# A change to a kernel

A Trainium2 kernel in raw Bass. Each change is traced through the code before it is run; then its result is given, and at the end why.

## The inputs

From the reference program:

~~~python
kernel_name = 'mk_cond_resid_d4_seqx_r4_8e9143'
~~~

The reference program's inputs, by name, type and shape:

~~~text
x: float32 [16, 256, 256]
itok_B_0_7: int32 [16]
condB_zX: float32 [16]
condB_zY: float32 [16]
condB_zR: float32 [16]
fside_BxSxS_0: float32 [16, 256, 256]
itok_B_18_1004: int32 [16]
itok_B_0_2: int32 [16]
L0_cond_weight: float32 [8, 256, 256]
L0_cond_bias: float32 [8, 256]
L2_cond_Wq: float32 [256, 256]
L2_cond_bq: float32 [256]
L2_cond_Wk: float32 [256, 256]
L2_cond_bk: float32 [256]
L2_cond_Wv: float32 [256, 256]
L2_cond_bv: float32 [256]
L2_cond_Wo: float32 [256, 256]
L2_cond_bo: float32 [256]
L2_cond_b_prev: float32 [1, 1, 256]
L2_cond_b_self: float32 [1, 1, 256]
L3_cond_wi: float32 [5, 256, 1024]
L3_cond_wo: float32 [5, 1024, 256]
L3_cond_swi: float32 [2, 256, 1024]
L3_cond_swo: float32 [2, 1024, 256]
L3_cond_g1: float32 [768, 256]
L3_cond_g2: float32 [256, 3]
~~~

## The kernel

This version passes the check below. Parts that the changes do not touch are left out, as marked.

~~~python
from contextlib import ExitStack
import numpy as np
import concourse.bass as bass
from concourse import mybir
ALU = mybir.AluOpType
ACT = mybir.ActivationFunctionType
F32 = mybir.dt.float32
F32R = mybir.dt.float32r
BF16 = mybir.dt.bfloat16
F16 = mybir.dt.float16
I32 = mybir.dt.int32
AX_X = mybir.AxisListType.X
P = 128
B = 16
S = 256
D = 256
C = D // P
H = 16
DH = D // H
SCALE = 1.0 / DH ** 0.5
HALF = H // 2
F = 1024
FC = F // P
NE = 3
CHOSEN = 2
# ... lines 26 to 35 stand in the diff
NU = len(USES)
assert NU % 2 == 0
# ... lines 38 to 49 stand in the diff
DVE_LATER = {"H2": "S1", "H3": "S5", "H4": "S9", "H5": "S13", "H6": "mT", "aT": "relu"}
AFTER = {name: rest.split() for name, rest in STEP}
FRONT = ATTENTION[FIRST_HALF:] + EARLY + ATTENTION[:FIRST_HALF]
# ... lines 53 to 57 left out
LAGS = (EARLY + ATTENTION[:FIRST_HALF] + ["x_parts", "w_parts", "s_parts", "x1_parts", "x2_parts", "react", "self"],
        ATTENTION[FIRST_HALF:] + ["half", "norm", "pvend", "att", "aT", "wo", "x3_parts"]
        + [x for stage in ATTENTION[:FIRST_HALF] for x in AFTER.get(stage, []) if x not in ("sum", "self", "store")])
# ... lines 61 to 67 stand in the diff
    for name in names:
        if not isinstance(i, int) or 0 <= i - LAG[name] < B:
            yield name, i - LAG[name]
NPROB = 3
BEHIND = 3
DVE_PARTS = [h for h in range(H) if h % 2]
# ... lines 74 to 80 stand in the diff
        return
    eng.wait_ge(sem, value)
def build(nc, x, side, seq_len, subject, label, z, w0, b0, wqkvo, vecs, wi, wo, swi, swo,
          g1, g2, consts, iota, out):
    with ExitStack() as ctx:
        def sb(name, shape, dt=F32):
            return ctx.enter_context(nc.sbuf_tensor(name, shape, dt))
        def bank(name):
            return ctx.enter_context(nc.psum_tensor(name, [P, 512], F32))
        def sem(name):
            return ctx.enter_context(nc.semaphore(name))
# ... lines 92 to 94 left out
        lin_hi = sb("lin_hi", [P, 4, C * D], F32R)
        lin_lo = sb("lin_lo", [P, 4, C * D], F32R)
        gate1 = sb("gate1", [P, NE * C, D])
# ... lines 98 to 104 stand in the diff
        len_f = sb("len_f", [B, 1])
        subject_sb = sb("subject_sb", [1, B], I32)
        label_sb = sb("label_sb", [1, B], I32)
# ... lines 108 to 111 left out
        z_sb = sb("z_sb", [P, 3])
        z_neg = sb("z_neg", [P, 1])
        z_mid = sb("z_mid", [P, 1])
        x1T = sb("x1T", [P, C, S])
        att = sb("att", [P, C, D])
        ak_hi = sb("ak_hi", [P, C, S], F32R)
        ak_lo = sb("ak_lo", [P, C, S], F32R)
        x_hi = sb("x_hi", [P, C, S], F32R)
        x_lo = sb("x_lo", [P, C, S], F32R)
        s_hi = sb("s_hi", [P, C, S], F32R)
        s_lo = sb("s_lo", [P, C, S], F32R)
        p_hi = sb("p_hi", [P, C, S], F32R)
        p_lo = sb("p_lo", [P, C, S], F32R)
        ksT = sb("ksT", [P, C, S])
        react = sb("react", [P, C, S])
        beside = sb("beside", [P, C, S])
        v_rest = beside
        q_full = sb("q_full", [P, C, S])
        x2b = sb("x2b", [P, C, S])
# ... lines 131 to 150 stand in the diff
        gate_h = sb("gate_h", [P, C, P])
        gate_s = sb("gate_s", [P, 12])
# ... lines 153 to 159 stand in the diff
        out_bank = [bank("out0"), bank("out1")]
        choice_in = sem("choice_in")
        consts_in = sem("consts_in")
        gate_in = sem("gate_in")
        lin_in = sem("lin_in")
        consts_set = sem("consts_set")
        bias_done = sem("bias_done")
        mask_set = sem("mask_set")
        rows_set = sem("rows_set")
# ... lines 169 to 174 left out
        raw_in = sem("raw_in")
        shared_in = [sem("shared_even_in"), sem("shared_odd_in")]
# ... lines 177 to 183 stand in the diff
        x1_split = sem("x1_split")
        beside_done = sem("beside_done")
# ... lines 186 to 188 left out
        q_split = sem("q_split")
# ... lines 190 to 194 left out
        q_placed = sem("q_placed")
        k_placed = sem("k_placed")
        mask_placed = sem("mask_placed")
        max_placed = sem("max_placed")
# ... lines 199 to 233 left out
        stored = sem("stored")
# ... lines 235 to 237 left out
        def front_psum(name):
            return front_bank[USE[name] % 2]
        def chunked(t):
            return t[:, :].rearrange("p (c t) -> p c t", c=C)
        def wait_filled(eng, i, name):
            wait(eng, filled, NU, i, USE[name] + 1)
        def wait_freed_dve(eng, i, name):
            wait(eng, freed_dve, len(DVE_ORDER), i, DVE_ORDER.index(name) + 1)
        def wait_freed_act(eng, i, name):
            wait(eng, freed_act, len(ACT_ORDER), i, ACT_ORDER.index(name) + 1)
# ... lines 248 to 261 left out
        def _(sp):
# ... lines 263 to 268 left out
            def load_w0(who):
                sp.dma_start(w0_raw[:, :, :], w0[bass.ds(who, 1)].rearrange("o (k p) f -> p (o k) f", p=P)).then_inc(w0_in, 16)
            def load_small(b, who):
                sp.dma_start(b0_sb[:, :], b0[bass.ds(who, 1)].rearrange("o p c -> (o p) c")).then_inc(small_in, 16)
                sp.dma_start(z_sb[:, :], z[bass.ds(b, 1)].to_broadcast([P, 3])).then_inc(small_in, 16)
            def load_wi(kind):
                sp.dma_start(raw[:, :].rearrange("p (k f) -> p k f", k=C),
                             wi[bass.ds(kind, 1)].rearrange("o (k p) f -> p (o k) f", p=P)).then_inc(raw_in, 16)
            def load_wo(kind):
                sp.dma_start(raw[:, :].rearrange("p (f d) -> p f d", d=D),
                             wo[bass.ds(kind, 1)].rearrange("o (f p) d -> p (o f) d", p=P)).then_inc(raw_in, 16)
            def load_shared(n):
                e, half, (_, at) = n // 4, n % 2, shared_piece(n)
                if n % 4 < 2:
                    sp.dma_start(raw[:, at], swi[e, half * P:(half + 1) * P]).then_inc(shared_in[half], 16)
                else:
# ... lines 285 to 328 stand in the diff
                    load_wi(kind)
                elif name == "wo_load":
                    kind = chooser(label_sb, i, wo.shape[0])
                    wait(sp, w_split, PARTS, i, SHARED + 1)
                    load_wo(kind)
                elif name == "store":
                    wait(sp, mixed, 1, i, 1)
                    sp.dma_start(out[bass.ds(i, 1)].rearrange("o (c p) t -> p (o c) t", p=P), e_out[:, CHOSEN, :, :]).then_inc(stored, 16)
# ... lines 337 to 340 left out
            load_small(0, chooser(subject_sb, 0, w0.shape[0]))
            load_s(0)
            sp.dma_start(vec[:, :, :], vecs).then_inc(consts_in, 16)
# ... lines 344 to 357 stand in the diff
            sp.wait_ge(lin_split, 4)
            load_shared(1)
            sp.dma_start(gate1[:, :, :], g1.rearrange("(k p) f -> p k f", p=P)).then_inc(gate_in, 16)
            sp.dma_start(gate2[:, :, :], g2.rearrange("(k p) f -> p k f", p=P)).then_inc(gate_in, 16)
            sp.wait_ge(choice_in, 32)
            sp.wait_ge(stored, 16)
            sp.wait_ge(rows_set, 2)
# ... lines 365 to 383 left out
        def _(pe):
# ... lines 385 to 415 left out
            def attend(i, h):
# ... lines 417 to 419 left out
                for t in range(C):
                    if h == HALF:
                        wait(pe, pv_freed, 2 * C, i, t + 1)
                    acc = pv_bank[t][:, (h % HALF) * VW:(h % HALF + 1) * VW]
                    for k in range(C):
                        at = k * S + t * P
# ... lines 426 to 429 left out
            def front(name, i):
# ... lines 431 to 442 left out
                psum = open_bank(i, name)
                if name == "x1":
# ... lines 445 to 464 stand in the diff
                    wait(pe, x2_split, 1, i, 1)
                    last = feature_major(psum, linear(1), x_hi, x_lo)
                elif name == "vp":
                    last = token_major(psum, linear(2), x_hi, x_lo)
                elif name[0] == "S":
                    h = int(name[1:])
                    if h == 0:
# ... lines 472 to 481 stand in the diff
                        last = nc.tensor.transpose(psum[0:H, t * P:(t + 1) * P], s_max[:, t, :], ident[:, :])
# ... lines 483 to 493 stand in the diff
            def hidden(s, j):
                e = s // STEPS
                (hi, _), (lo, _) = expert_w(exp_hi, e), expert_w(exp_lo, e)
                if s == 0:
# ... lines 498 to 500 left out
                    pe.wait_ge(rows_set, 4)
# ... lines 502 to 506 left out
                for f in range(2):
                    at = (2 * (s % STEPS) + f) * P
# ... lines 509 to 527 left out
            def rest(name, j):
# ... lines 529 to 549 left out
            def bias_products():
                pe.wait_ge(lin_in, 64)
                pe.wait_ge(consts_in, 16 * 6)
                for c in range(C):
                    for k in range(C):
                        at = k * D + c * P
                        nc.tensor.matmul(pv_bank[0][:, c:c + 1], raw[:, at:at + P], vec[:, k, B_SELF:B_SELF + 1],
                                         start=(k == 0), stop=(k == C - 1))
                for c in range(C):
                    for k in range(C):
                        at = C * D + k * D + c * P
                        last = nc.tensor.matmul(pv_bank[0][:, 2 + 2 * c:4 + 2 * c], raw[:, at:at + P],
# ... lines 562 to 571 stand in the diff
                elif name == "vs":
                    pe.wait_ge(lin_split, 4)
# ... lines 574 to 586 left out
            for i in range(LAST, B + 2):
                for name, seq in in_turn(i):
# ... lines 589 to 610 stand in the diff
                    nc.scalar.activation(s_hi[:, :, :], s_raw[:, :, :], ACT.Copy).then_inc(in_hi, 1)
                elif name == "react":
                    wait_freed_dve(act, i, "x1")
                    nc.scalar.activation(react[:, :, :], x1T[:, :, :], ACT.Identity, bias=z_mid[:, :], scale=z_neg[:, :]
                                         ).then_inc(react_done, 1)
                elif name == "ks":
                    wait_filled(act, i, name)
                    psum = chunked(front_psum(name))
# ... lines 619 to 624 stand in the diff
                    psum = chunked(front_psum(name))
                    for c in range(C):
# ... lines 627 to 633 stand in the diff
                elif name == "x2_parts":
# ... lines 635 to 641 stand in the diff
                elif name == "vp":
                    wait_filled(act, i, name)
                    psum = chunked(front_psum(name))
# ... lines 645 to 650 left out
                elif name[0] == "E":
# ... lines 652 to 657 left out
                    if h not in DVE_PARTS:
                        if h >= NPROB:
                            wait(act, pv_done, H, i, h - NPROB + 1)
                        last = nc.scalar.activation(prob_hi[:, h % NPROB, :], psum[:, :], ACT.Exp, scale=SCALE)
                    last.then_inc(freed_act, 1)
            def shared_hi_part(n):
                to, at = shared_piece(n)
                act.wait_ge(shared_in[n % 2], 16 * (n // 2 + 1))
                nc.scalar.activation(exp_hi[:, n // 4, to], raw[:, at], ACT.Copy).then_inc(shared_hi, 1)
            def chosen_hi_part(first, last, loaded, j):
                wait(act, raw_in, 32, j, 16 * loaded)
                at = first % (C * F)
                nc.scalar.activation(exp_hi[:, CHOSEN, first:last], raw[:, at:at + last - first], ACT.Copy).then_inc(chosen_hi, 1)
            def keep_output(e, j):
                wait(act, step_done, LSTEPS, j, (e + 1) * STEPS)
                if e == 0:
                    wait(act, stored, 16, j, 16)
                for c in range(C):
                    last = nc.scalar.activation(e_out[:, e, c, :], out_bank[c][:, 0:S], ACT.Copy)
                last.then_inc(e_out_done, 1)
# ... lines 678 to 684 stand in the diff
                    last.then_inc(att_hi_done, 1)
                elif name == "wi_part":
# ... lines 687 to 701 left out
                elif name == "x3_parts":
                    wait(act, x3_done, 1, j, 1)
                    nc.scalar.activation(x3_hi[:, :, :], x3T[:, :, :], ACT.Copy).then_inc(x3_hi_done, 1)
                elif name == "sum":
                    wait(act, gate_set, 1, j, 1)
                    for e in (0, 1):
                        n = 9 + (e + 1) % NE
                        nc.scalar.activation(e_out[:, e, :, :], e_out[:, e, :, :], ACT.Copy, scale=gate_s[:, n:n + 1]).then_inc(scaled, 1)
            def stage(name, seq):
                if name in USE or name in ("x_parts", "w_parts", "s_parts", "x1_parts", "x2_parts", "react"):
                    front(name, seq)
                else:
# ... lines 714 to 720 stand in the diff
                        shared_hi_part(SHARED_AT.index(name))
            with act.Fori(FIRST, LAST) as i:
# ... lines 723 to 728 left out
        def _(dve):
            link_sems = {"early": early_link, "attention": attention_link, "rest": rest_link}
            linked = dict.fromkeys(LINKS, 0)
            def link(ins, stretch, seq):
# ... lines 733 to 747 stand in the diff
                def rest_of(src, hi, lo):
                    return nc.vector.tensor_tensor(lo[:, :, :], src[:, :, :], hi[:, :, :].bitcast(F32), ALU.subtract)
                psum = chunked(front_psum(name)) if name in USE else None
                if name == "x_parts":
# ... lines 752 to 757 stand in the diff
                    for c in range(C):
                        last = nc.vector.scalar_tensor_tensor(x1T[:, c, :], psum[:, c, :], b0_sb[:, c:c + 1], x_raw[:, c, :],
                                                              ALU.add, ALU.add)
                    last.then_inc(freed_dve, 1)
                elif name == "x1_parts":
                    wait(dve, x1_hi, 1, i, 1)
                    rest_of(x1T, x_hi, x_lo).then_inc(x1_split, 1)
# ... lines 765 to 770 left out
                elif name == "lap":
                    wait_filled(dve, i, name)
                    nc.vector.scalar_tensor_tensor(react[:, :, :], psum, z_sb[:, 0:1], react[:, :, :],
                                                   ALU.mult, ALU.add).then_inc(freed_dve, 1)
                elif name == "x2_parts":
                    wait(dve, x2_hi, 1, i, 1)
                    rest_of(react, x_hi, x_lo).then_inc(x2_split, 1)
                elif name == "self":
# ... lines 779 to 785 stand in the diff
                        v = psum[:, t, :].rearrange("p (h d) -> p h d", d=DH)
                        first, second = (v_cols[:, t, :, n * DH:(n + 1) * DH] for n in range(2))
                        nc.vector.tensor_tensor(v_rest[:, t, :].rearrange("p (h d) -> p h d", d=DH), v, first, ALU.subtract)
                        last = nc.vector.tensor_tensor(second, v, first, ALU.subtract)
                    last.then_inc(freed_dve, 1)
                    for c in range(C):
                        nc.vector.tensor_scalar(x2b[:, c, :], react[:, c, :], vec[:, c, BO:BO + 1], None, ALU.add)
                elif name[0] == "S":
                    h = int(name[1:])
                    wait_filled(dve, i, name)
                    nc.vector.tensor_reduce(s_max[:, :, h:h + 1], psum, AX_X, ALU.max).then_inc(freed_dve, 1)
                    if h == H - 1:
# ... lines 798 to 800 left out
                        nc.vector.tensor_tensor(d_self[:, :, :], s_self[:, :, :], s_max[:, :, :], ALU.subtract
                                                ).then_inc(d_self_done, 1)
# ... lines 803 to 811 stand in the diff
                    if h >= NPROB:
                        wait(dve, pv_done, H, i, h - NPROB + 1)
                    linkf(nc.vector.tensor_copy(prob_hi[:, h % NPROB, :], prob[:, h % NPROB, :]))
                    nc.vector.tensor_tensor(prob_lo[:, h % NPROB, :], prob[:, h % NPROB, :], prob_hi[:, h % NPROB, :],
                                            ALU.subtract).then_inc(prob_split_dve, 1)
                if name in ("half", "att"):
                    half = 0 if name == "half" else 1
                    wait(dve, pv_done, H, i, HALF * (half + 1))
# ... lines 820 to 822 left out
                    for t in range(C):
# ... lines 824 to 826 left out
                        nc.vector.tensor_tensor(den[:, t, heads], sums[:, :, 3 * DH], p_self[:, t, heads], ALU.add).then_inc(pv_freed, 1)
# ... lines 828 to 841 left out
            def rest(name, j):
# ... lines 843 to 891 left out
                elif name == "mix":
# ... lines 893 to 895 left out
                    nc.vector.tensor_scalar(gate_s[:, 9:12], gate_s[:, 4:7], gate_s[:, 8:9], None, ALU.mult).then_inc(gate_set, 1)
# ... lines 897 to 906 left out
            def setup():
                dve.wait_ge(lin_in, 64)
                for n, w in enumerate(LIN_ORDER):
                    cols = slice(w * C * D, (w + 1) * C * D)
                    nc.vector.tensor_copy(lin_hi[:, w, :], raw[:, cols]).then_inc(lin_hi_done, 1)
                    dve.wait_ge(lin_hi_done, n + 1)
# ... lines 913 to 919 stand in the diff
                dve.wait_ge(bias_done, 1)
                nc.vector.tensor_tensor(ebias[:, 0, :], pv_bank[0][:, 0:2], vec[:, :, BQ], ALU.add)
                nc.vector.tensor_tensor(ebias[:, 1, :], pv_bank[0][:, 3:6:2], vec[:, :, BK], ALU.add)
                nc.vector.tensor_tensor(ebias[:, 2, :], pv_bank[0][:, 2:6:2], vec[:, :, BK], ALU.add).then_inc(consts_set, 1)
                dve.wait_ge(consts_set, 3)
# ... lines 925 to 931 left out
        def _(pool):
            def split_shared(n):
                to, at = shared_piece(n)
# ... lines 935 to 937 left out
            def split_chosen(first, last, n, j):
                wait(pool, chosen_hi, PARTS, j, n)
                at = first % (C * F)
                nc.gpsimd.tensor_tensor(exp_lo[:, CHOSEN, first:last], raw[:, at:at + last - first],
                                        exp_hi[:, CHOSEN, first:last].bitcast(F32), ALU.subtract).then_inc(w_split, 1)
            def stage(name, i):
                first = isinstance(i, int) and i == 0
# ... lines 945 to 949 left out
                elif name in ("x_parts", "w_parts", "s_parts"):
                    n = ("x_parts", "w_parts", "s_parts").index(name)
                    raw_part, hi, lo = ((x_raw, x_hi, x_lo), (w0_raw, p_hi, p_lo), (s_raw, s_hi, s_lo))[n]
                    wait(pool, in_hi, 3, i, n + 1)
                    nc.gpsimd.tensor_tensor(lo[:, :, :], raw_part[:, :, :], hi[:, :, :].bitcast(F32), ALU.subtract).then_inc(in_split, 1)
                elif name == "x1":
                    wait_freed_dve(pool, i, "x1")
                    nc.gpsimd.tensor_tensor(beside[:, :, 1:S - 1], x1T[:, :, 0:S - 2], x1T[:, :, 2:S], ALU.add)
# ... lines 958 to 967 stand in the diff
                    wait(pool, scaled, NE - 1, i, NE - 1)
                    wait(pool, chosen_added, 1, i, 1)
                    nc.gpsimd.tensor_tensor(y, y, e_out[:, 0, :, :], ALU.add).then_inc(mix_link, 1)
                    wait(pool, mix_link, 1, i, 1)
                    nc.gpsimd.tensor_tensor(y, y, e_out[:, 1, :, :], ALU.add).then_inc(mixed, 1)
                elif name == "vp":
                    wait_freed_dve(pool, i, "vp")
                    for t in range(C):
                        second, third = (v_cols[:, t, :, n * DH:(n + 1) * DH] for n in (1, 2))
                        last = nc.gpsimd.tensor_tensor(third, v_rest[:, t, :].rearrange("p (h d) -> p h d", d=DH), second, ALU.subtract)
                    last.then_inc(v_split, 1)
                elif name == "mT":
                    wait(pool, p_self_done, 1, i, 1)
                    own = v_self[:, :, :].rearrange("p t (h d) -> p (t h) d", d=DH)
                    nc.gpsimd.tensor_tensor(own, own, p_self[:, :, :].rearrange("p t h -> p (t h)").unsqueeze(2).to_broadcast([P, C * H, DH]),
                                            ALU.mult).then_inc(own_done, 1)
                elif name[0] == "E" and int(name[1:]) not in DVE_PARTS:
                    h = int(name[1:])
                    wait_freed_act(pool, i, name)
                    nc.gpsimd.tensor_tensor(prob_lo[:, h % NPROB, :], prob[:, h % NPROB, :], prob_hi[:, h % NPROB, :],
# ... lines 988 to 995 stand in the diff
            for i in range(FIRST):
# ... lines 997 to 1004 left out
def kernel(**inputs):
# ... lines 1006 to 1044 stand in the diff
~~~

## The check

Each version is built for the chip and then run in the instruction-level simulator with its race detector on. The run must end, and the outputs must be finite and agree with the reference within bounds. A version can fail by a data race, a semaphore race, a deadlock, NaN or inf, wrong values, a read of memory that it has not written, or a refusal by the build. The simulator fills memory that was never written with NaN and refuses most reads of bytes that still belong to an earlier tile.

## Change 1, to the kernel above

~~~diff
--- before.py
+++ after.py
@@ -26,10 +26,13 @@
 STEPS = 4
 LSTEPS = NE * STEPS
 VW = 3 * DH + 1
-ROWS_MAX = 3 * DH + 1
-ROWS_EXP = ROWS_MAX + 2
+Q_BANDS = [0, 0, 0, 1, 1, 2]
+K_BANDS = [0, 1, 2, 0, 1, 0]
+MASK_ROW = len(Q_BANDS) * DH
+ROWS_MAX = MASK_ROW + 1
+ROWS_EXP = ROWS_MAX + 3
 MASKED = -1.0e30
-EARLY = ["x1", "ks", "q", "lap", "vs"]
+EARLY = ["x1", "q", "ks", "lap", "vs"]
 ATTENTION = (["kp", "vp"] + [f"S{h}" for h in range(H)] + ["mT"] + [f"E{h}" for h in range(H)])
 USES = EARLY + ATTENTION
 USE = {name: n for n, name in enumerate(USES)}
@@ -38,12 +41,10 @@
 ACT_FREES = {"ks", "q", "vs"} | {f"E{h}" for h in range(H)}
 ACT_ORDER = [x for x in USES if x in ACT_FREES]
 DVE_ORDER = [x for x in USES if x not in ACT_FREES]
-HI_OF = {name: n + 1 for n, name in enumerate(["q", "kp"])}
-NHI = len(HI_OF)
 STEP = [("S7", "H4 x_parts"), ("S8", "w_parts"), ("S9", "P3"), ("S10", "s_parts"), ("S11", "H5 wo_part0"),
         ("S13", "P4 wo_part1"), ("S15", "H6 wo_part2"), ("mT", "P5 H7 P6 gate0 wo_part3"), ("E1", "H8"),
         ("E2", "P7"), ("E4", "H9"), ("E6", "P8"), ("E10", "half H10"), ("E12", "norm P9 gate1"), ("E14", "H11"),
-        ("E15", "P10 pvend att"), ("x1", "P11 gate2 x1_parts"), ("ks", "aT gate relu react"), ("q", "logits"),
+        ("E15", "P10 pvend att"), ("x1", "P11 gate2 x1_parts"), ("q", "aT gate relu react"), ("ks", "logits"),
         ("lap", "mix x2_parts scale wo"), ("vs", "x3_parts"), ("vp", "sum H0 self H1 P0 H2"), ("S1", "P1 wi_part"),
         ("S3", "H3 store wo_load"), ("S5", "P2")]
 FIRST_HALF = ATTENTION.index("S5") + 1
@@ -61,7 +62,7 @@
 LAG = {x: 0 if x in LAGS[0] else 1 if x in LAGS[1] else 2 for x in BODY}
 SHARED_AT = ["vs", "kp", "vp", "S1", "S4", "S7", "S10", "S13"]
 SHARED = len(SHARED_AT)
-LIN_ORDER = [1, 0, 2, 3]
+LIN_ORDER = [0, 1, 2, 3]
 PARTS = 5
 FIRST, LAST = 2, B
 def in_turn(i, names=BODY):
@@ -74,7 +75,7 @@
 N_LO_DVE = [sum(g in DVE_PARTS for g in range(h + 1)) for h in range(H)]
 N_LO_POOL = [h + 1 - N_LO_DVE[h] for h in range(H)]
 BQ, BK, BO, BV, B_PREV, B_SELF, NVEC = range(7)
-LINKS = {"early": 3, "attention": 3 + H // 2, "rest": NE * C + 2}
+LINKS = {"early": 4, "attention": 4 + H // 2, "rest": NE * C + 2}
 def wait(eng, sem, per_turn, turn, n):
     value = turn * per_turn + n
     if isinstance(value, int) and value <= 0:
@@ -98,7 +99,7 @@
         gate2 = sb("gate2", [P, C, 3])
         ident = sb("ident", [P, P])
         head_ones = sb("head_ones", [P, C * H])
-        lap_mats = sb("lap_mats", [P, 4 * P], F32R)
+        lap_mats = sb("lap_mats", [P, C * P], F32R)
         vec = sb("vec", [P, C, NVEC])
         ebias = sb("ebias", [P, 3, C])
         len_sb = sb("len_sb", [B, 1], I32)
@@ -131,20 +132,24 @@
         x3T = sb("x3T", [P, C, S])
         x3_hi = sb("x3_hi", [P, C, S], F32R)
         x3_lo = sb("x3_lo", [P, C, S], F32R)
-        q_rows = sb("q_rows", [P, HALF, S], F32R)
-        k_rows = sb("k_rows", [P, HALF, S], F32R)
+        q_rows = sb("q_rows", [P, H, S], BF16)
+        k_rows = sb("k_rows", [P, H, S], BF16)
         v_self = sb("v_self", [P, C, D])
         v_cols = sb("v_cols", [P, C, H, VW], BF16)
         s_self = sb("s_self", [P, C, H])
         s_max = sb("s_max", [P, C, H])
         d_self = sb("d_self", [P, C, H])
         p_self = sb("p_self", [P, C, H])
-        max_rows = sb("max_rows", [H, 2, S], F32R)
+        max_rows = sb("max_rows", [H, 3, S], BF16)
         mask_rows = max_rows[0:B, 0, :]
         prob = sb("prob", [P, NPROB, 2 * S])
         prob_hi = sb("prob_hi", [P, NPROB, 2 * S], F16)
         prob_lo = sb("prob_lo", [P, NPROB, 2 * S], F16)
         den = sb("den", [P, C, H])
+        q_parts = [prob_hi[:, n, :].bitcast(BF16).rearrange("p (c t) -> p c t", c=C) for n in range(3)]
+        k_parts = [prob_lo[:, n, :].bitcast(BF16).rearrange("p (c t) -> p c t", c=C) for n in range(3)]
+        q_rest, k_rest = (prob[:, n, :].rearrange("p (c t) -> p c t", c=C) for n in range(2))
+        max_rest = prob[0:H, 2, 0:S]
         hid_hi = sb("hid_hi", [P, 2, 2 * S], F32R)
         hid_lo = sb("hid_lo", [P, 2, 2 * S], F32R)
         e_out = sb("e_out", [P, NE, C, S])
@@ -153,7 +158,7 @@
         gate_terms = sb("gate_terms", [P, D])
         iota_sb = gate_terms[0:B, :]
         ones = sb("ones", [P, 1])
-        mask_dram = nc.dram_tensor("mask_scratch", (B, S), F32R, kind="Internal").ap()
+        mask_dram = nc.dram_tensor("mask_scratch", (B, S), BF16, kind="Internal").ap()
         front_bank = [bank("front0"), bank("front1")]
         pv_bank = [bank("pv0"), bank("pv1")]
         hid_bank = [bank("hid0"), bank("hid1")]
@@ -177,7 +182,10 @@
         filled = sem("filled")
         freed_act = sem("freed_act")
         freed_dve = sem("freed_dve")
-        hi_done = sem("hi_done")
+        q_part_done = sem("q_part_done")
+        q_rest_done = sem("q_rest_done")
+        k_part_done = sem("k_part_done")
+        k_rest_done = sem("k_rest_done")
         in_hi = sem("in_hi")
         in_split = sem("in_split")
         self_done = sem("self_done")
@@ -285,44 +293,44 @@
                     chunks = F // 2
                     sp.dma_start(raw[:, at].rearrange("p (f d) -> p f d", d=D),
                                  swo[e, half * chunks:(half + 1) * chunks].rearrange("(f p) d -> p f d", p=P)).then_inc(shared_in[half], 16)
-            def place(rows, part, first_row, done):
-                for e in range(2):
-                    sp.dma_start(rows[64 * e + first_row:64 * e + first_row + DH, :, :].bitcast(F32),
-                                 part[64 * e:64 * e + 64, :, :].bitcast(F32)).then_inc(done, 16)
+            def place(rows, bands, parts, n, done):
+                for band, part in enumerate(bands):
+                    if part == n:
+                        sp.dma_start(rows[band * DH:(band + 1) * DH, :, :], parts[n]).then_inc(done, 16)
             def stage(name, i):
                 if name == "x1":
                     who = chooser(subject_sb, (i + 1) % B, w0.shape[0])
                     wait_freed_dve(sp, i, "x1")
                     load_x((i + 1) % B)
-                    sp.dma_start(k_rows[3 * DH:64 + 3 * DH + 1:64, :, :].bitcast(F32),
-                                 mask_dram[bass.ds(i, 1), :].bitcast(F32).unsqueeze(1).to_broadcast([2, HALF, S])
-                                 ).then_inc(mask_placed, 16)
+                    sp.dma_start(k_rows[MASK_ROW:MASK_ROW + 1, :, :],
+                                 mask_dram[bass.ds(i, 1), :].unsqueeze(1).to_broadcast([1, H, S])).then_inc(mask_placed, 16)
                     wait(sp, in_split, 3, i, 3)
                     load_w0(who)
                     load_s((i + 1) % B)
                 elif name == "q":
-                    wait(sp, hi_done, NHI, i, HI_OF["q"])
-                    place(q_rows, p_hi, 0, q_placed)
-                    place(q_rows, p_hi, 2 * DH, q_placed)
+                    wait(sp, q_part_done, 2, i, 1)
+                    place(q_rows, Q_BANDS, q_parts, 0, q_placed)
                 elif name == "lap":
+                    wait(sp, q_part_done, 2, i, 2)
+                    place(q_rows, Q_BANDS, q_parts, 1, q_placed)
                     wait(sp, q_split, 1, i, 1)
-                    place(q_rows, p_lo, DH, q_placed)
+                    place(q_rows, Q_BANDS, q_parts, 2, q_placed)
                 elif name == "kp":
-                    wait(sp, hi_done, NHI, i, HI_OF["kp"])
-                    place(k_rows, ak_hi, 0, k_placed)
-                    place(k_rows, ak_hi, DH, k_placed)
+                    wait(sp, k_part_done, 2 * C, i, C)
+                    place(k_rows, K_BANDS, k_parts, 0, k_placed)
+                    wait(sp, k_part_done, 2 * C, i, 2 * C)
+                    place(k_rows, K_BANDS, k_parts, 1, k_placed)
                     wait_freed_dve(sp, i, "kp")
-                    place(k_rows, ak_lo, 2 * DH, k_placed)
+                    place(k_rows, K_BANDS, k_parts, 2, k_placed)
                 elif name == "self":
                     who = chooser(subject_sb, (i + 1) % B, w0.shape[0])
                     wait(sp, x2_split, 1, i, 1)
                     load_small((i + 1) % B, who)
                 elif name == "mT":
                     wait_freed_dve(sp, i, "mT")
-                    for j in range(2):
+                    for j in range(3):
                         row = ROWS_MAX + j
-                        sp.dma_start(q_rows[row:64 + row + 1:64, :, :].bitcast(F32),
-                                     max_rows[:, j, :].bitcast(F32)).then_inc(max_placed, 16)
+                        sp.dma_start(q_rows[row:row + 1, :, :], max_rows[:, j, :]).then_inc(max_placed, 16)
                 elif name == "E12":
                     kind = chooser(label_sb, i, wi.shape[0])
                     wait(sp, w_split, PARTS, i, SHARED)
@@ -344,14 +352,14 @@
             for n in LIN_ORDER:
                 sp.dma_start(raw[:, n * C * D:(n + 1) * C * D].rearrange("p (k f) -> p k f", k=C),
                              wqkvo[n].rearrange("(k p) f -> p k f", p=P)).then_inc(lin_in, 16)
-            sp.dma_start(e_out[:, 0, :, :].rearrange("p c t -> p (c t)"), consts[:, P:5 * P]).then_inc(consts_in, 16)
+            sp.dma_start(e_out[:, 0, 0, :], consts[:, P:3 * P]).then_inc(consts_in, 16)
             sp.dma_start(ident[:, :], consts[:, 0:P]).then_inc(consts_in, 16)
             sp.dma_start(iota_sb, iota).then_inc(consts_in, 16)
             sp.dma_start(len_sb[:, :], seq_len).then_inc(consts_in, 16)
-            sp.dma_start(head_ones[:, :], consts[:, 5 * P:5 * P + C * H]).then_inc(consts_in, 16)
+            sp.dma_start(head_ones[:, :], consts[:, 3 * P:3 * P + C * H]).then_inc(consts_in, 16)
             sp.dma_start(label_sb[:, :], label).then_inc(choice_in, 16)
             sp.wait_ge(mask_set, 1)
-            sp.dma_start(mask_dram.bitcast(F32), mask_rows.bitcast(F32)).then_inc(stored, 16)
+            sp.dma_start(mask_dram, mask_rows).then_inc(stored, 16)
             sp.wait_ge(bias_done, 1)
             sp.wait_ge(lin_split, 2)
             load_shared(0)
@@ -445,20 +453,16 @@
                     wait(pe, in_split, 3, i, 2)
                     last = feature_major(psum, (p_hi, p_lo), x_hi, x_lo)
                 elif name == "ks":
-                    wait(pe, in_split, 3, i, 3)
                     last = feature_major(psum, linear(1), s_hi, s_lo)
                 elif name == "q":
+                    wait(pe, in_split, 3, i, 3)
                     last = feature_major(psum, linear(0), s_hi, s_lo)
                 elif name == "lap":
                     wait(pe, x1_split, 1, i, 1)
                     for c in range(C):
-                        acc = psum[:, c * S:(c + 1) * S]
-                        own = lap_mats[:, c * P:(c + 1) * P]
-                        across = lap_mats[:, (2 + c) * P:(3 + c) * P]
-                        nc.tensor.matmul(acc, own, x_hi[:, c, :], start=True, stop=False)
-                        nc.tensor.matmul(acc, own, x_lo[:, c, :], start=False, stop=False)
-                        nc.tensor.matmul(acc, across, x_hi[:, 1 - c, :], start=False, stop=False)
-                        last = nc.tensor.matmul(acc, across, x_lo[:, 1 - c, :], start=False, stop=True)
+                        acc, beside_c = psum[:, c * S:(c + 1) * S], lap_mats[:, c * P:(c + 1) * P]
+                        nc.tensor.matmul(acc, beside_c, x_hi[:, 1 - c, :], start=True, stop=False)
+                        last = nc.tensor.matmul(acc, beside_c, x_lo[:, 1 - c, :], start=False, stop=True)
                 elif name == "vs":
                     last = token_major(psum, linear(2), s_hi, s_lo)
                 elif name == "kp":
@@ -472,10 +476,9 @@
                         wait(pe, q_placed, 16 * 6, i, 16 * 6)
                         wait(pe, k_placed, 16 * 6, i, 16 * 6)
                         wait(pe, mask_placed, 16, i, 16)
-                    at, slot = 64 * (h // HALF), h % HALF
                     for t in range(C):
-                        last = nc.tensor.matmul(psum[:, t * S:(t + 1) * S], q_rows[at:at + ROWS_MAX, slot, t * P:(t + 1) * P],
-                                                k_rows[at:at + ROWS_MAX, slot, :], start=True, stop=True)
+                        last = nc.tensor.matmul(psum[:, t * S:(t + 1) * S], q_rows[0:ROWS_MAX, h, t * P:(t + 1) * P],
+                                                k_rows[0:ROWS_MAX, h, :], start=True, stop=True)
                 elif name == "mT":
                     wait(pe, max_done, 1, i, 1)
                     for t in range(C):
@@ -483,11 +486,10 @@
                 elif name[0] == "E":
                     h = int(name[1:])
                     if h == 0:
-                        wait(pe, max_placed, 16 * 2, i, 16 * 2)
-                    at, slot = 64 * (h // HALF), h % HALF
+                        wait(pe, max_placed, 16 * 3, i, 16 * 3)
                     for k in range(C):
-                        last = nc.tensor.matmul(psum[:, k * S:(k + 1) * S], k_rows[at:at + ROWS_EXP, slot, k * P:(k + 1) * P],
-                                                q_rows[at:at + ROWS_EXP, slot, :], start=True, stop=True)
+                        last = nc.tensor.matmul(psum[:, k * S:(k + 1) * S], k_rows[0:ROWS_EXP, h, k * P:(k + 1) * P],
+                                                q_rows[0:ROWS_EXP, h, :], start=True, stop=True)
                 last.then_inc(filled, 1)
                 if name[0] == "E" and int(name[1:]) >= BEHIND:
                     attend(i, int(name[1:]) - BEHIND)
@@ -562,10 +564,10 @@
                                                 vec[:, k, B_PREV:B_PREV + 2], start=(k == 0), stop=(k == C - 1))
                 last.then_inc(bias_done, 1)
             def setup_before(name):
-                if name == "ks":
+                if name == "q":
                     bias_products()
                     pe.wait_ge(lin_split, 1)
-                elif name == "q":
+                elif name == "ks":
                     pe.wait_ge(lin_split, 2)
                 elif name == "lap":
                     pe.wait_ge(consts_set, 1)
@@ -589,22 +591,12 @@
                     stage(name, seq)
         @block.scalar
         def _(act):
-            def round_hi(i, name, dst, bias=None):
-                wait_filled(act, i, name)
-                psum = chunked(front_psum(name))
-                if bias is None:
-                    last = nc.scalar.activation(dst[:, :, :], psum, ACT.Copy)
-                else:
-                    for c in range(C):
-                        last = nc.scalar.activation(dst[:, c, :], psum[:, c, :], ACT.Identity, bias=bias[:, c:c + 1])
-                last.then_inc(hi_done, 1)
             def front(name, i):
                 if name == "x_parts":
                     wait(act, x_in, 16, i, 16)
                     nc.scalar.activation(x_hi[:, :, :], x_raw[:, :, :], ACT.Copy).then_inc(in_hi, 1)
                 elif name == "w_parts":
                     wait(act, w0_in, 16, i, 16)
-                    wait(act, q_placed, 16 * 6, i, 0)
                     nc.scalar.activation(p_hi[:, :, :], w0_raw[:, :, :], ACT.Copy).then_inc(in_hi, 1)
                 elif name == "s_parts":
                     wait(act, s_in, 16, i, 16)
@@ -619,6 +611,8 @@
                     for c in range(C):
                         last = nc.scalar.activation(ksT[:, c, :], psum[:, c, :], ACT.Identity, bias=ebias[:, 1, c:c + 1])
                     last.then_inc(freed_act, 1)
+                    wait(act, q_rest_done, 1, i, 1)
+                    nc.scalar.activation(q_parts[1], q_rest, ACT.Copy).then_inc(q_part_done, 1)
                 elif name == "q":
                     wait_filled(act, i, name)
                     wait(act, qk_done, 1, i - 1, 1)
@@ -627,7 +621,7 @@
                         last = nc.scalar.activation(q_full[:, c, :], psum[:, c, :], ACT.Identity, bias=ebias[:, 0, c:c + 1])
                     last.then_inc(freed_act, 1)
                     wait_freed_act(act, i, name)
-                    nc.scalar.activation(p_hi[:, :, :], q_full[:, :, :], ACT.Copy).then_inc(hi_done, 1)
+                    nc.scalar.activation(q_parts[0], q_full[:, :, :], ACT.Copy).then_inc(q_part_done, 1)
                 elif name == "x1_parts":
                     wait_freed_dve(act, i, "x1")
                     nc.scalar.activation(x_hi[:, :, :], x1T[:, :, :], ACT.Copy).then_inc(x1_hi, 1)
@@ -635,7 +629,14 @@
                     wait_freed_dve(act, i, "lap")
                     nc.scalar.activation(x_hi[:, :, :], react[:, :, :], ACT.Copy).then_inc(x2_hi, 1)
                 elif name == "kp":
-                    round_hi(i, name, ak_hi, ebias[:, 2, :])
+                    wait_filled(act, i, name)
+                    psum = chunked(front_psum(name))
+                    for c in range(C):
+                        nc.scalar.activation(k_parts[0][:, c, :], psum[:, c, :], ACT.Identity, bias=ebias[:, 2, c:c + 1]
+                                             ).then_inc(k_part_done, 1)
+                    for c in range(C):
+                        wait(act, k_rest_done, C, i, c + 1)
+                        nc.scalar.activation(k_parts[1][:, c, :], k_rest[:, c, :], ACT.Copy).then_inc(k_part_done, 1)
                 elif name == "vs":
                     wait_filled(act, i, name)
                     nc.scalar.activation(v_self[:, :, :], chunked(front_psum(name)), ACT.Copy).then_inc(freed_act, 1)
@@ -678,7 +679,6 @@
             def rest(name, j):
                 if name == "aT":
                     wait(act, att_turned, 1, j, 1)
-                    wait(act, k_placed, 16 * 6, j, 16 * 6)
                     psum = chunked(pv_bank[0])
                     for c in range(C):
                         last = nc.scalar.activation(ak_hi[:, c, :], psum[:, c, :], ACT.Identity, bias=vec[:, c, BV:BV + 1])
@@ -714,7 +714,7 @@
                     rest(name, seq)
             for i in range(FIRST):
                 for name, seq in in_turn(i):
-                    if seq == 0 and name == "ks":
+                    if seq == 0 and name == "q":
                         act.wait_ge(consts_set, 3)
                     stage(name, seq)
                     if seq == 0 and name in SHARED_AT:
@@ -733,15 +733,6 @@
                 linked[stretch] += 1
                 ins.then_inc(link_sems[stretch], 1)
                 wait(dve, link_sems[stretch], LINKS[stretch], seq, linked[stretch])
-            def lo_part(i, name, hi, lo, bias=None):
-                wait(dve, hi_done, NHI, i, HI_OF[name])
-                psum = chunked(front_psum(name))
-                if bias is None:
-                    return nc.vector.tensor_tensor(lo[:, :, :], psum, hi[:, :, :].bitcast(F32), ALU.subtract)
-                for c in range(C):
-                    last = nc.vector.scalar_tensor_tensor(lo[:, c, :], psum[:, c, :], bias[:, c:c + 1],
-                                                          hi[:, c, :].bitcast(F32), ALU.add, ALU.subtract)
-                return last
             def front(name, i):
                 def linkf(ins):
                     link(ins, "early" if name in EARLY + ["x_parts", "react"] else "attention", i)
@@ -752,6 +743,7 @@
                     wait(dve, small_in, 32, i, 32)
                     nc.vector.tensor_scalar(z_neg[:, :], z_sb[:, 2:3], -1.0, None, ALU.mult)
                     linkf(nc.vector.scalar_tensor_tensor(z_mid[:, :], z_sb[:, 1:2], -2.0, z_sb[:, 2:3], ALU.mult, ALU.add))
+                    linkf(nc.vector.scalar_tensor_tensor(z_mid[:, :], z_sb[:, 0:1], -2.0, z_mid[:, :], ALU.mult, ALU.add))
                     nc.vector.tensor_scalar(z_mid[:, :], z_mid[:, :], 1.0, None, ALU.add)
                 elif name == "x1":
                     wait_filled(dve, i, name)
@@ -779,7 +771,14 @@
                     wait(dve, self_done, 1, i, 1)
                     nc.vector.tensor_copy(s_self[:, :, :], pv_bank[0][:, 0:C * H].rearrange("p (t h) -> p t h", h=H))
                 elif name == "kp":
-                    lo_part(i, name, ak_hi, ak_lo, ebias[:, 2, :]).then_inc(freed_dve, 1)
+                    for c in range(C):
+                        wait(dve, k_part_done, 2 * C, i, c + 1)
+                        nc.vector.scalar_tensor_tensor(k_rest[:, c, :], psum[:, c, :], ebias[:, 2, c:c + 1], k_parts[0][:, c, :],
+                                                              ALU.add, ALU.subtract).then_inc(k_rest_done, 1)
+                    for c in range(C):
+                        wait(dve, k_part_done, 2 * C, i, C + c + 1)
+                        last = nc.vector.tensor_tensor(k_parts[2][:, c, :], k_rest[:, c, :], k_parts[1][:, c, :], ALU.subtract)
+                    last.then_inc(freed_dve, 1)
                 elif name == "vp":
                     wait(dve, v_hi, 1, i, 1)
                     for t in range(C):
@@ -803,9 +802,11 @@
                 elif name == "mT":
                     wait_filled(dve, i, name)
                     rows = front_psum(name)[0:H, 0:S]
-                    linkf(nc.vector.tensor_scalar(max_rows[:, 0, :], rows, -1.0, None, ALU.mult))
-                    nc.vector.scalar_tensor_tensor(max_rows[:, 1, :], rows, -1.0, max_rows[:, 0, :].bitcast(F32),
-                                                   ALU.mult, ALU.subtract).then_inc(freed_dve, 1)
+                    first, second, third = (max_rows[:, n, :] for n in range(3))
+                    linkf(nc.vector.tensor_scalar(first, rows, -1.0, None, ALU.mult))
+                    nc.vector.scalar_tensor_tensor(max_rest, rows, -1.0, first, ALU.mult, ALU.subtract)
+                    linkf(nc.vector.scalar_tensor_tensor(second, rows, -1.0, first, ALU.mult, ALU.subtract))
+                    nc.vector.tensor_tensor(third, max_rest, second, ALU.subtract).then_inc(freed_dve, 1)
                 if name[0] == "E" and int(name[1:]) in DVE_PARTS:
                     h = int(name[1:])
                     wait_freed_act(dve, i, name)
@@ -913,7 +914,7 @@
                     nc.vector.tensor_tensor(lin_lo[:, w, :], raw[:, cols], lin_hi[:, w, :].bitcast(F32), ALU.subtract
                                             ).then_inc(lin_split, 1)
                 dve.wait_ge(consts_in, 16 * 6)
-                nc.vector.tensor_copy(lap_mats[:, :], e_out[:, 0, :, :].rearrange("p c t -> p (c t)")).then_inc(consts_set, 1)
+                nc.vector.tensor_copy(lap_mats[:, :], e_out[:, 0, 0, :]).then_inc(consts_set, 1)
                 nc.vector.tensor_copy(len_f[:, :], len_sb[:, :]).then_inc(consts_set, 1)
                 dve.wait_ge(consts_set, 2)
                 nc.vector.tensor_scalar(mask_rows, iota_sb, len_f[:, :], MASKED, ALU.is_ge, ALU.mult).then_inc(mask_set, 1)
@@ -958,10 +959,13 @@
                     ends = x1T[:, :, 1:S - 1:S - 3]
                     nc.gpsimd.tensor_tensor(beside[:, :, 0:S:S - 1], ends, ends, ALU.add).then_inc(beside_done, 1)
                 elif name == "q":
-                    wait(pool, hi_done, NHI, i, HI_OF["q"])
-                    nc.gpsimd.tensor_tensor(p_lo[:, :, :], q_full[:, :, :], p_hi[:, :, :].bitcast(F32), ALU.subtract).then_inc(q_split, 1)
+                    wait(pool, q_part_done, 2, i, 1)
+                    nc.gpsimd.tensor_tensor(q_rest, q_full[:, :, :], q_parts[0], ALU.subtract).then_inc(q_rest_done, 1)
+                elif name == "ks":
+                    wait(pool, q_part_done, 2, i, 2)
+                    nc.gpsimd.tensor_tensor(q_parts[2], q_rest, q_parts[1], ALU.subtract).then_inc(q_split, 1)
                 elif name == "vs":
-                    wait_freed_act(pool, i, "q")
+                    wait_freed_act(pool, i, "ks")
                     nc.gpsimd.tensor_tensor(ksT[:, :, :], ksT[:, :, :], q_full[:, :, :], ALU.mult).then_inc(qk_done, 1)
                 elif name == "sum":
                     y = e_out[:, CHOSEN, :, :]
@@ -988,8 +992,8 @@
                                             ALU.subtract).then_inc(prob_split_pool, 1)
                 if first and name in SHARED_AT:
                     split_shared(SHARED_AT.index(name))
-            nc.gpsimd.memset(q_rows[:, :, :].bitcast(F32), 1.0).then_inc(rows_set, 1)
-            nc.gpsimd.memset(k_rows[:, :, :].bitcast(F32), 1.0).then_inc(rows_set, 1)
+            nc.gpsimd.memset(q_rows[:, :, :], 1.0).then_inc(rows_set, 1)
+            nc.gpsimd.memset(k_rows[:, :, :], 1.0).then_inc(rows_set, 1)
             nc.gpsimd.memset(v_cols[:, :, :, :], 1.0).then_inc(rows_set, 1)
             nc.gpsimd.memset(ones[:, :], 1.0).then_inc(rows_set, 1)
             pool.wait_ge(rows_set, 4)
@@ -1006,39 +1010,41 @@
     import concourse.bacc as bacc
     from concourse.bass_utils import run_bass_kernel_spmd as run
     a = {k: np.ascontiguousarray(v) for k, v in inputs.items()}
-    order = [8 * c + 4 * e + n for e in range(2) for n in range(4) for c in range(2)]
-    v_perm = np.array([h * DH + d for h in order for d in range(DH)])
-    qk_perm = np.array([P * c + 64 * e + DH * n + d for c in range(2) for e in range(2) for d in range(DH) for n in range(4)])
-    wqkvo = np.stack([a["L2_cond_Wq"][:, qk_perm], a["L2_cond_Wk"][:, qk_perm], a["L2_cond_Wv"][:, v_perm],
-                      a["L2_cond_Wo"][v_perm, :]])
+    feat = np.array([C * p + c for c in range(C) for p in range(P)])
+    qk_perm = np.array([(C * n + c) * DH + d for c in range(C) for d in range(DH) for n in range(HALF)])
+    wqkvo = np.stack([a["L2_cond_Wq"][feat][:, qk_perm], a["L2_cond_Wk"][feat][:, qk_perm], a["L2_cond_Wv"][feat],
+                      a["L2_cond_Wo"][:, feat]])
     def by_partition(v):
         return v.reshape(C, P).T
-    vecs = np.stack([by_partition(v) for v in (a["L2_cond_bq"][qk_perm], a["L2_cond_bk"][qk_perm], a["L2_cond_bo"], a["L2_cond_bv"][v_perm],
-                                               a["L2_cond_b_prev"].reshape(D), a["L2_cond_b_self"].reshape(D))], axis=2)
-    lap = np.zeros((D, D), np.float32)
-    for m in range(D):
-        lap[m, m] = -2.0
-        for k in (m - 1, m + 1):
-            lap[k if 0 <= k < D else 2 * m - k, m] += 1.0
+    vecs = np.stack([by_partition(v) for v in (a["L2_cond_bq"][qk_perm], a["L2_cond_bk"][qk_perm], a["L2_cond_bo"][feat],
+                                               a["L2_cond_bv"], a["L2_cond_b_prev"].reshape(D)[feat],
+                                               a["L2_cond_b_self"].reshape(D)[feat])], axis=2)
+    lap = np.zeros((C, P, P), np.float32)
+    for m in range(P):
+        for c in range(C):
+            for k in (C * m + c - 1, C * m + c + 1):
+                k = k if 0 <= k < D else 2 * (C * m + c) - k
+                lap[c, k // C, m] += 1.0
     ones = np.zeros((P, C, H), np.float32)
     for c in range(C):
         for m in range(P):
-            ones[m, c, (m // 64) * HALF + 2 * (m % 4) + c] = 1.0
-    consts = np.concatenate([np.eye(P, dtype=np.float32), lap[0:P, 0:P], lap[P:, P:], lap[P:, 0:P], lap[0:P, P:],
-                             ones.reshape(P, C * H)], axis=1)
+            ones[m, c, C * (m % HALF) + c] = 1.0
+    consts = np.concatenate([np.eye(P, dtype=np.float32), lap[0], lap[1], ones.reshape(P, C * H)], axis=1)
     iota = np.tile(np.arange(S, dtype=np.float32), (B, 1))
+    g1 = a["L3_cond_g1"].reshape(NE, D, D)[:, feat].reshape(NE * D, D)
+    back = np.argsort(feat)
     arrays = {
-        "x": a["x"].transpose(0, 2, 1), "side": a["fside_BxSxS_0"].transpose(0, 2, 1), "seq_len": a["itok_B_18_1004"].reshape(B, 1),
+        "x": a["x"].transpose(0, 2, 1)[:, feat], "side": a["fside_BxSxS_0"].transpose(0, 2, 1)[:, feat], "seq_len": a["itok_B_18_1004"].reshape(B, 1),
         "subject": a["itok_B_0_7"].reshape(1, B), "label": a["itok_B_0_2"].reshape(1, B),
         "z": np.stack([a["condB_zX"], a["condB_zY"], a["condB_zR"]], axis=1),
-        "w0": a["L0_cond_weight"].transpose(0, 2, 1), "b0": a["L0_cond_bias"].reshape(-1, C, P).transpose(0, 2, 1),
+        "w0": a["L0_cond_weight"].transpose(0, 2, 1)[:, feat][:, :, feat], "b0": a["L0_cond_bias"][:, feat].reshape(-1, C, P).transpose(0, 2, 1),
         "wqkvo": wqkvo, "vecs": vecs,
-        "wi": a["L3_cond_wi"], "wo": a["L3_cond_wo"], "swi": a["L3_cond_swi"], "swo": a["L3_cond_swo"],
-        "g1": a["L3_cond_g1"], "g2": a["L3_cond_g2"], "consts": consts, "iota": iota,
+        "wi": a["L3_cond_wi"][:, feat], "wo": a["L3_cond_wo"][:, :, feat], "swi": a["L3_cond_swi"][:, feat],
+        "swo": a["L3_cond_swo"][:, :, feat], "g1": g1, "g2": a["L3_cond_g2"], "consts": consts, "iota": iota,
     }
     arrays = {f"in_{k}": np.ascontiguousarray(v) for k, v in arrays.items()}
     nc = bacc.Bacc("TRN2", target_bir_lowering=False, num_devices=1, dynamic_dma_scratch_size=1024)
     args = [nc.dram_tensor(k, v.shape, mybir.dt.from_np(v.dtype), kind="ExternalInput").ap() for k, v in arrays.items()]
     out = nc.dram_tensor("out", (B, D, S), F32, kind="ExternalOutput").ap()
     build(nc, *args, out)
-    return np.ascontiguousarray(run(nc, [arrays], core_ids=[0]).results[0]["out"].transpose(0, 2, 1))
+    return np.ascontiguousarray(run(nc, [arrays], core_ids=[0]).results[0]["out"][:, back].transpose(0, 2, 1))
~~~

### Trace

1. Hunks in order.
   - Constants: Q_BANDS/K_BANDS, MASK_ROW = 96, ROWS_MAX = 97, ROWS_EXP = 100.
   - EARLY swaps `q` and `ks`; HI_OF is dropped; STEP keys and LIN_ORDER follow; LINKS early 4, attention 4 + 8.
   - `lap_mats` halves; `q_rows`/`k_rows` become [P,16,256] BF16; `max_rows` is [16,3,256] BF16.
   - `q_parts` alias `prob_hi`, `k_parts` alias `prob_lo`, the rests alias `prob`; `mask_dram` is BF16.
   - Semaphores `q_part_done`, `q_rest_done`, `k_part_done`, `k_rest_done` replace `hi_done`.
   - SP: `place`, mask, max and consts DMAs. PE: `lap`, S and E operands, `in_split` moved to `q`. ACT: `q`, `ks`, `kp`; waits on `q_placed` and `k_placed` dropped. DVE: `z_mid`, `kp`, `mT`. Pool: `q`, `ks`, `vs`, memsets.
   - Host: features interleaved by `feat`, heads by the new `qk_perm`, output through `back`.

2. Do the bands count correctly? Part 0 of Q occupies 0,1,2; part 1 occupies 3,4; part 2 occupies 5. K has 0 in 0,3,5, 1 in 1,4 and 2 in 2. Products are q0k0, q0k1, q0k2, q1k0, q1k1, q2k0. Each side issues six DMAs, 96 per turn, matching `16 * 6`. Mask row 96 meets a one in `q_rows`; maxima rows 97 to 99 meet ones in `k_rows`, and max_placed gets 48 = `16 * 3`.

3. Does `place` put heads where they belong? The source flat index is p*512 + c*256 + t with p = 8d + n; the target is d*4096 + h*256 + t. So h = 2n + c. `qk_perm` at c*128 + 8d + n gives head `C * n + c`, dimension d. `ones[m, c, C * (m % HALF) + c]` agrees, and V is in natural order. That layout is coherent.

4. Feature interleaving: chunk c, partition p is feature 2p + c. Neighbours have the other parity, so `x_hi[:, 1 - c, :]` holds all of them. At the ends, -1 reflects to 1 and 256 to 254, still the other parity. The lost diagonal -2 returns as `z_sb[:, 0:1], -2.0` in `z_mid`, where `z_sb[:, 0:1]` is exactly the factor on the lap psum. Weights, biases and output use `feat` or `back` along these features. Values look right. The middle multiplication by x1T is left out of the print.

5. Who still reads the aliased bytes at `q` in turn i? The last user of prob_hi slot 0 is head 15 of turn i-1. PE issues `pvend` before x1 and q, and ACT has `wait_filled(act, i, name)` for q. The Trainium skill's TensorE page says matmuls complete in program order, so these reads have ended. Slots 1 and 2, prob_lo and prob follow from later fills.

6. Do the DMAs finish before E0 overwrites the aliases? PE's S0 waits for q_placed and k_placed at 96(i+1), and E0 is filled after it. `max_rest` in slot 2 is finished before max_placed, which PE awaits at E0. ACT waits for filled E0. Closed.

7. Q chain, turn 0: ACT makes part 0, q_part_done 1. Pool makes q_rest, q_rest_done 1. ACT in `ks` awaits it, q_part_done 2. Pool `ks` makes part 2, q_split. SP waits 1, then 2, then q_split. Turn 7 needs 15, 8, 16; turn 15 needs 31, 16, 32. No cycle. The `vs` product waits for ks freed, which on ACT follows q freed.

8. Removed waits: `p_hi` and `ak_hi` no longer feed DMAs, so the q_placed and k_placed waits have nothing to guard. `in_split` 3 moved to q, which now precedes ks. Startup uses lin_split 1 for q, 2 for ks, with weights 0 and 1 in that order; ACT awaits consts_set 3 at q.

9. `mT` on DVE: first is linked; `max_rest` comes before second; second is linked; third reads both. The link on second follows `max_rest` on the strict FIFO engine. Added links are one early and one attention, equal to the LINKS changes.

10. Types and space: BF16 matmul operands on both sides, contraction 97 or 100 from partition 0. Row tensors stay 8192 bytes per partition; others shrink. DMA ends share BF16. The consts slice P:3P is 256 columns, matching `e_out[:, 0, 0, :]`.

11. K chain: ACT runs `activation(k_parts[0][:, c, :], psum[:, c, :], ...).then_inc(k_part_done, 1)` for c = 0 and 1 with no wait between. DVE has `wait(dve, k_part_done, 2 * C, i, c + 1)` and then reads `psum[:, c, :]`. At turn 0 the value 1 releases DVE while ACT starts c = 1. Counts are right: 1, 2, then rests 1, 2, then 3, 4; turn 7 begins at 28 and turn 15 at 60. SP awaits +2 and +4. The bytes are disjoint too. Are the banks?

12. `front_bank` is [P,512] F32, 2 KiB, one bank. `chunked` makes c = 0 columns 0-255 and c = 1 columns 256-511 of it. So ACT reads columns 256-511 while DVE reads columns 0-255, in the same bank and all four quadrants. Nothing orders ACT's second read against DVE's first. The removed `lo_part` waited for `hi_done`, raised in `kp` only by ACT's `last`, so the whole bank was read before DVE entered. The skill's PSUM page says two engines on one bank and quadrant collide even for two reads at disjoint columns. The new per-chunk increment opens that pair at every turn.

13. Weighing: layout, aliases, counts and startup close. The one pair left open is ACT's c = 1 read and DVE's c = 0 read in `kp`. No bytes overlap and neither writes, so the doubt is whether the checker reports read against read. By the chip's rule it is a bank conflict, met first in turn 0. The forecast is a bank conflict there, held with moderate confidence.

Verdict before the run: it fails with a data race (chance of passing: 50 in 100).

### Result

The version failed with a data race.

~~~text
PsumBankConflict: PSUM bank conflict (core 0): DVE READ(front1) and the earlier Activation READ(front1) both use PSUM bank 1, partitions 0-31, and nothing orders them: the earlier instruction is Activation instruction #16 and engine DVE is only synchronized with Activation instructions through #15.
Prior Instruction I-2763 : ACT Activation out=[dt.bfloat16@prob_lo_set+256:[[1536, 128], [1, 256]]] in=[dt.float32@front1_set+256:[[512, 128], [1, 256]], dt.float32@ebias_set+5:[[6, 128], [1, 1]], 1, 0] func=ActivationFunctionType.Identity  update:S[k_part_done]++1
Current Instruction I-3431 : DVE TensorScalarPtr wait:S[k_part_done]>=1 out=[dt.float32@prob_set+512:[[1536, 128], [1, 256]]] in=[dt.float32@front1_set:[[512, 128], [1, 256]], dt.float32@ebias_set+4:[[6, 128], [1, 1]], dt.bfloat16@prob_lo_set:[[1536, 128], [1, 256]]] op0=AluOpType.add reverse0=False op1=AluOpType.subtract reverse1=False apply_transpose=False is_tensor_scalar_addr=False is_scalar_tensor_tensor=True is_tensor_tensor_scan=False negate_second_output=False  update:S[k_rest_done]++1
~~~

## Trying a fix

Steps 11 to 13 found it: I-2763 is ACT's c = 1 read of `front1`, and I-3431 is DVE's c = 0 read, released by `k_part_done` at 1. The first DVE loop must await count C before either read; ACT's later passes read only `k_rest`.

~~~diff
--- before.py
+++ after.py
@@ -772,6 +772,6 @@
                     nc.vector.tensor_copy(s_self[:, :, :], pv_bank[0][:, 0:C * H].rearrange("p (t h) -> p t h", h=H))
                 elif name == "kp":
-                    for c in range(C):
-                        wait(dve, k_part_done, 2 * C, i, c + 1)
+                    wait(dve, k_part_done, 2 * C, i, C)
+                    for c in range(C):
                         nc.vector.scalar_tensor_tensor(k_rest[:, c, :], psum[:, c, :], ebias[:, 2, c:c + 1], k_parts[0][:, c, :],
                                                               ALU.add, ALU.subtract).then_inc(k_rest_done, 1)
~~~

Both ACT reads of the bank now precede both DVE reads. ACT's first two increments need nothing that DVE does after the new wait, so there is no cycle; its third still needs `k_rest_done`, which DVE raises only after that wait, so there is no uncounted increment ahead of it. Totals stay four and two per turn, and no space changes. The remaining risk is a second fault hidden by this early stop, in the aliases or in left-out lines; the traced orders make a pass likely. Chance of passing: 83 in 100.

The patched version passed the check.

The pass confirms that awaiting count C before the first `k_rest` product removes the conflict in `kp`, and that no second fault follows it in the check; the patched version was not run on a chip. This cures the fault: one wait is hoisted and raised, with no order beyond what the shared bank needs. It gives up the overlap of DVE's c = 0 product with ACT's c = 1 read and keeps the rest of the change.

## Why change 1 failed

The deciding rule is on the Trainium skill's PSUM page: two engines may not access one bank and quadrant at once, even for two reads of disjoint columns. The old kernel was protected by `wait(dve, hi_done, NHI, i, HI_OF[name])`, since in `kp` only ACT's `last` raised `hi_done`, to the count that this wait asks for.

A chip can be harmed: by that page, overlapping ScalarE and VectorE reads raise `PSUM_COLLISION` and mostly return wrong data. Whether these two overlap on a chip was not run.

The trace in hindsight. The forecast was right, and steps 11 and 12 decided it, with the right engines, columns and bank. The result settles the doubt left in step 13: the checker does report a read against a read. The failing run stopped at the conflict, so it did not show the later turns that step 12 also claimed. The patched version keeps the aliases, chains and layout of steps 2 to 10 and passes, so no second fault shows there. Step 4 leaned on a left-out multiplication by x1T, and step 5 on the left-out issue of `pvend`; neither bore on the finding.

To carry over. When a producer's single increment after a loop becomes one increment per chunk, check whether the chunks share a PSUM bank and a 32-partition quadrant. Each access by one engine must then be ordered before or after each access by the other, even if both only read disjoint columns; waiting for the first engine's last access is one way to do so.
